# A change to a kernel

A Trainium2 kernel in raw Bass. Each change is traced through the code before it is run; then its result is given, and at the end why.

## The inputs

From the reference program:

~~~python
kernel_name = 'mk_adj_preln_d1_adj_r2_cb8bfc'
_drawn_inputs = setup_inputs
def setup_inputs(seed: int=0):
    np.random.seed(seed)
    _w = jnp.asarray
    def _rec_inputs():
        import jax
        import jax.numpy as jnp
        _gk = jax.random.key(seed)
        x = -0.0002928 + 1 * jax.random.normal(jax.random.fold_in(_gk, 1), (4096, 256), jnp.float32)
        _a = jax.random.bernoulli(jax.random.fold_in(_gk, 2), 0.000976562, (4096, 4096))
        adj = _a.astype(jnp.int32)
        return (x, adj)
    x, adj = _rec_inputs()
    def _L0_gnn_setup():
        import jax, jax.numpy as jnp
        import numpy as np
        N_X, N_NEIGH, D_IN, D_HID, D_OUT = (4096, 4096, 256, 32, 128)
        NEG_BIG = -9000000000000000.0
        key = jax.random.key(seed)
        ks = jax.random.split(key, 16)
        s_in = 1.0 / np.sqrt(D_IN)
        s_hid = 1.0 / np.sqrt(D_HID)
        return {'x': jax.random.normal(ks[0], (N_X, D_IN), jnp.float32), 'neigh': jax.random.normal(ks[1], (N_NEIGH, D_IN), jnp.float32), 'adj': jax.random.randint(ks[2], (N_X, N_NEIGH), 0, 2, jnp.int32), 'Wx1': jax.random.uniform(ks[3], (D_IN, D_HID), jnp.float32, -s_in, s_in), 'bx1': jnp.zeros((D_HID,), jnp.float32), 'Wx2': jax.random.uniform(ks[4], (D_HID, D_HID), jnp.float32, -s_hid, s_hid), 'bx2': jnp.zeros((D_HID,), jnp.float32), 'Wn1': jax.random.uniform(ks[5], (D_IN, D_HID), jnp.float32, -s_in, s_in), 'bn1': jnp.zeros((D_HID,), jnp.float32), 'Wn2': jax.random.uniform(ks[6], (D_HID, D_HID), jnp.float32, -s_hid, s_hid), 'bn2': jnp.zeros((D_HID,), jnp.float32), 'Wv': jax.random.uniform(ks[7], (D_IN, D_OUT), jnp.float32, -s_in, s_in), 'bv': jnp.zeros((D_OUT,), jnp.float32), 'Wfx': jax.random.uniform(ks[8], (D_IN, D_OUT), jnp.float32, -s_in, s_in), 'bfx': jnp.zeros((D_OUT,), jnp.float32)}
    _L0_gnn_all = _L0_gnn_setup()
    _L0_gnn_in = {k: v for k, v in _L0_gnn_all.items() if k in ('neigh', 'Wx1', 'bx1', 'Wx2', 'bx2', 'Wn1', 'bn1', 'Wn2', 'bn2', 'Wv', 'bv', 'Wfx', 'bfx')}
    del _L0_gnn_all
    return {'x': x, 'adj': adj, 'L0_gnn_neigh': _L0_gnn_in['neigh'], 'L0_gnn_Wx1': _L0_gnn_in['Wx1'], 'L0_gnn_bx1': _L0_gnn_in['bx1'], 'L0_gnn_Wx2': _L0_gnn_in['Wx2'], 'L0_gnn_bx2': _L0_gnn_in['bx2'], 'L0_gnn_Wn1': _L0_gnn_in['Wn1'], 'L0_gnn_bn1': _L0_gnn_in['bn1'], 'L0_gnn_Wn2': _L0_gnn_in['Wn2'], 'L0_gnn_bn2': _L0_gnn_in['bn2'], 'L0_gnn_Wv': _L0_gnn_in['Wv'], 'L0_gnn_bv': _L0_gnn_in['bv'], 'L0_gnn_Wfx': _L0_gnn_in['Wfx'], 'L0_gnn_bfx': _L0_gnn_in['bfx']}
def setup_inputs(seed=0):
    import zlib
    import numpy as np
    out = dict(_drawn_inputs(seed))
    spreads = {'L0_gnn_bx1': (0.0, 2.0),
     'L0_gnn_bx2': (0.0, 0.585),
     'L0_gnn_bn1': (0.0, 2.0),
     'L0_gnn_bn2': (0.0, 2.0),
     'L0_gnn_bv': (0.0, 0.1),
     'L0_gnn_bfx': (0.0, 0.1)}
    factors = {'L0_gnn_Wx1': 8.0, 'L0_gnn_Wx2': 8.0, 'L0_gnn_Wn1': 8.0, 'L0_gnn_Wn2': 8.0}
    for name, (base, spread) in spreads.items():
        noise = np.random.default_rng([zlib.crc32(name.encode()), seed]).standard_normal(out[name].shape)
        drawn = base * np.exp(spread * noise) if base else spread * noise
        out[name] = jnp.asarray(drawn.astype(out[name].dtype))
    for name, factor in factors.items():
        out[name] = (out[name] * factor).astype(out[name].dtype)
    return out
~~~

## The kernel

This version passes the check below. Parts that the changes do not touch are left out, as marked.

~~~python
import concourse.bass as bass
from concourse import mybir
from contextlib import ExitStack
def preln_gnn(nc, x, adj, neigh, Wx1, bx1, Wx2, bx2, Wn1, bn1, Wn2, bn2, Wv, bv, Wfx, bfx, out):
    f32, bf16, f16, i32, u32 = (mybir.dt.float32, mybir.dt.bfloat16, mybir.dt.float16, mybir.dt.int32,
                                mybir.dt.uint32)
    ALU = mybir.AluOpType
    ACT = mybir.ActivationFunctionType
    AX = mybir.AxisListType
    P = 128
    N, D = x.shape
    M = neigh.shape[0]
    H = Wx1.shape[1]
    DO = Wv.shape[1]
    KD = D // P
    R = 4
    G = N // (P * R)
    NT = N // P
    GW = P * R
    TW = DO + H
    MC = M // P
    Q = M // 512
    BIG = float(2 ** 100)
    EPS = 1e-5
    NQ = 4
    QW = M // NQ
    QP = QW + 8
    S = NQ * 8
    SS = S + 1
    C = 5
    E = C * P
    NONE = 8192
    assert N == M and KD == 2
    x_v = x.rearrange("(g p r) d -> g p r d", p=P, r=R)
# ... lines 35 to 39 left out
    with ctx:
        def sb(name, shape, dt=f32):
            return ctx.enter_context(nc.sbuf_tensor(name, shape, dt))
        def sem(name):
            return ctx.enter_context(nc.semaphore(name))
        table = nc.dram_tensor("table", (M + 1, TW), f32).ap()
# ... lines 46 to 49 left out
        before = sb("before", [P, P], bf16)
# ... lines 51 to 87 left out
        xright = sb("xright", [P, NT, DO])
# ... lines 89 to 101 left out
        hitsum = sb("hitsum", [P, C])
        index = [sb(f"index{r}", [P, C], u32) for r in range(R)]
# ... lines 104 to 121 left out
        L = adjt[2][:].rearrange("p q w -> p (q w)")[:, 0:M].bitcast(f32)
        masked = adjt[3][:].rearrange("p q w -> p (q w)")[:, 0:M // 2].bitcast(bf16)
        naT = shared[0:H, :]
        V = xright
# ... lines 126 to 128 left out
        PT = [rowsT[1][:, k, :] for k in range(2)]
# ... lines 130 to 136 left out
        bankA = ctx.enter_context(nc.psum_tensor("bankA", [P, 1024], f32))
        bankB = ctx.enter_context(nc.psum_tensor("bankB", [P, 1024], f32))
        bankC = ctx.enter_context(nc.psum_tensor("bankC", [P, 1024], f32))
        bankD = ctx.enter_context(nc.psum_tensor("bankD", [P, 512], f32))
        bankF = ctx.enter_context(nc.psum_tensor("bankF", [P, 512], f32))
# ... lines 142 to 150 left out
        psProbT = bankC[:, 0:E]
        psOut = bankF[:, 0:DO]
        psCheck = bankD[:, 480:480 + NT]
        psMean = bankD[0:1, 384:384 + DO]
        dbank = [bankA[:, 0:512], bankA[:, 512:1024], bankB[:, 0:512], bankB[:, 512:1024], bankF[:]]
        weights_loaded = sem("weights_loaded")
        NVC = 8 + R
        NPC = 5 + R
        NWL = 12
# ... lines 160 to 177 left out
        vsum_added = sem("vsum_added")
        mean_ready = sem("mean_ready")
        vmean_copied = sem("vmean_copied")
        mean_stored = sem("mean_stored")
        stats_ready = sem("stats_ready")
        var_ready = sem("var_ready")
        vareps_ready = sem("vareps_ready")
        rstd_ready = sem("rstd_ready")
        shift_ready = sem("shift_ready")
        h_ready = sem("h_ready")
        xbias_ready = sem("xbias_ready")
        xright_loaded = sem("xright_loaded")
        adj_loaded = [sem(f"adj_loaded{r}") for r in range(R)]
        quarter_found = sem("quarter_found")
        adj_summed = sem("adj_summed")
        valid_ready = sem("valid_ready")
        value_ready = sem("value_ready")
        scanned = sem("scanned")
        spare_valid = sem("spare_valid")
        spare_cum = sem("spare_cum")
        total_ready = sem("total_ready")
        ends_ready = sem("ends_ready")
        end_copied = sem("end_copied")
        columns_ready = sem("columns_ready")
        places_ready = sem("places_ready")
        diff_made = sem("diff_made")
        diffs_copied = sem("diffs_copied")
        passed_ready = sem("passed_ready")
        picked = sem("picked")
        entries_copied = sem("entries_copied")
        hits_summed = sem("hits_summed")
        index_ready = sem("index_ready")
        gathered = [sem(f"gathered{r}") for r in range(R)]
        xat_ready = [sem(f"xat_ready{r}") for r in range(R)]
        colsT_made = sem("colsT_made")
        colsT_copied = sem("colsT_copied")
        scored = sem("scored")
# ... lines 215 to 243 left out
        d_xres = sem("d_xres")
        d_right = sem("d_right")
        d_stored = sem("d_stored")
        pe_gate, dve_gate, pool_gate = sem("pe_gate"), sem("dve_gate"), sem("pool_gate")
        def ahead(g, r):
            return g + r // R, r % R
        def through(t):
            return t + 1 + R
        def group_through(g):
            return g + 2
        def halves_through(g, half):
            return 2 * g + half + 3
        def group_exists(g):
            return not isinstance(g, int) or 0 <= g < G
        EARLY = -6
        LISTS, ATTENTION, BOTH = "l", "a", "la"
        def early(g, r):
            return isinstance(g, int) and R * g + r < R
        SEARCH = 3 * G
        PER_STEP = -(-2 * R * NQ // (SEARCH // 2 - 1))
        def quarters(k):
            return range(min(PER_STEP * k, 2 * R * NQ), min(PER_STEP * (k + 1), 2 * R * NQ))
        def group(g):
            return slice(R * g, R * (g + 1)) if isinstance(g, int) else bass.ds(R * g, R)
        def pair(g, half):
            t = R * g + R // 2 * half
            return slice(t, t + R // 2) if isinstance(g, int) else bass.ds(t, R // 2)
        def column(t):
            return slice(t, t + 1) if isinstance(t, int) else bass.ds(t, 1)
        def step_of(step, first, last):
            for t in range(first, last + 1):
                step(t // R, t % R)
        def exists(g, r):
            return not isinstance(g, int) or 0 <= R * g + r < NT
        block = ctx.enter_context(nc.Block())
        @block.sync
        def _(sp):
            def load(dst, src):
                sp.dma_start(dst, src).then_inc(weights_loaded, 16)
            for s, a, b_, c, d_ in (("n", Wn1, Wn2, Wv, bn1), ("x", Wx1, Wx2, Wfx, bx1)):
                load(w1[s][:], a.rearrange("(k p) h -> p k h", p=P))
# ... lines 285 to 291 left out
            for r in range(R):
                if r >= 2:
                    sp.wait_ge(nb.hidden, r - 1)
                sp.dma_start(adjt[r][:, :, 0:QW], adj_q[0, :, r]).then_inc(adj_loaded[r], 16)
            def adj_loads(g):
                for r in range(R):
                    t = R * g + r
                    sp.wait_ge(quarter_found, NQ * (t + 1))
                    sp.wait_ge(adj_summed, 2 * (t + 1) + 1)
                    sp.dma_start(adjt[r][:, :, 0:QW], adj_q[g + 1, :, r]).then_inc(adj_loaded[r], 16)
            with sp.Fori(0, 2) as g:
                adj_loads(g)
            adj_loads(2)
            with sp.Fori(0, G) as g:
                sp.dma_start(xright[:, bass.ds(R * g, R), :], x_v[g, :, :, DO:D]).then_inc(xright_loaded, 16)
            adj_loads(3)
            with sp.Fori(4, G - 1) as g:
                adj_loads(g)
            with sp.Fori(0, G) as g:
                sp.wait_ge(result_ready, through(R * g + R - 1))
                sp.dma_start(out_v[g, :, :, DO:D], xright[:, bass.ds(R * g, R), :]).then_inc(result_stored, 16)
            sp.wait_ge(result_stored, 16 * G)
            sp.wait_ge(flag_ready, 1)
            incomplete = sp.value_load(flag[0:1, 0:1], min_val=0, max_val=1)
            with sp.If(incomplete != 0):
                for b in range(2):
                    sp.wait_ge(xs.stored[b], 16 * (G // 2 + 1))
                sp.dma_start(V[:], tab_r[:, :, 0:DO]).then_inc(d_table, 16)
                sp.dma_start(na, tab_r[:, :, DO:TW]).then_inc(d_table, 16)
                for r in range(2):
                    sp.dma_start(d_adjt[r], adj_v[0, :, r, :]).then_inc(d_adj[r], 16)
                def dense_loads(g, last):
                    sp.wait_ge(d_right, R * g + 1)
                    sp.dma_start(xres[:], x_v[g, :, :, DO:D]).then_inc(d_xres, 16)
                    for r in range(2, R):
                        sp.wait_ge(d_mask, R * g + r - 1)
                        sp.dma_start(d_adjt[r % 2], adj_v[g, :, r, :]).then_inc(d_adj[r % 2], 16)
                    for r in range(0 if last else 2):
                        sp.wait_ge(d_mask, R * g + r + 3)
                        sp.dma_start(d_adjt[r], adj_v[g + 1, :, r, :]).then_inc(d_adj[r], 16)
                with sp.Fori(0, G - 1) as g:
                    dense_loads(g, False)
                dense_loads(G - 1, True)
        @block.gpsimd
        def _(pool):
            for b in range(2):
                pool.dma_start(rows[b][:], n_v[b]).then_inc(nb.rows_loaded[b], 16)
            def fill(t, v):
                nc.gpsimd.memset(t, v).then_inc(filled, 1)
                nfilled[0] += 1
            nfilled = [0]
            def select(m, op, fill_, base, mult=1, step=-1, n=P):
                pool.wait_ge(filled, nfilled[0])
                nc.gpsimd.affine_select(out=m, in_=m, compare_op=op, fill=fill_, base=base,
                                        pattern=[[step, n]], channel_multiplier=mult).then_inc(filled, 1)
                nfilled[0] += 1
            fill(ident[:], 0.0)
# ... lines 349 to 367 left out
            def numbers():
                pool.wait_ge(filled, nfilled[0])
                nc.gpsimd.memset(maskrow[:, 0:1], 0.0).then_inc(consts_ready, 1)
                nc.gpsimd.iota(colno[:], pattern=[[1, E]], base=0, channel_multiplier=0,
                               allow_small_or_imprecise_dtypes=True).then_inc(consts_ready, 1)
                nc.gpsimd.iota(colid[:], pattern=[[P, C]], base=1, channel_multiplier=1,
                               allow_small_or_imprecise_dtypes=True).then_inc(consts_ready, 1)
                nc.gpsimd.memset(halfneg[:], -0.5).then_inc(consts_ready, 1)
                nc.gpsimd.memset(vmean[:], 0.0).then_inc(consts_ready, 1)
                for r in range(R):
                    nc.gpsimd.memset(cols[r], 0.0).then_inc(consts_ready, 1)
            def reload(j, b, src):
                pool.wait_ge(nb.transposed, 2 * (j + 1))
                pool.dma_start(rows[b][:], src).then_inc(nb.rows_loaded[b], 16)
            def add_values(j, b):
                pool.wait_ge(nb.wide_copied, j + 2)
                pool.wait_ge(vsum_added, j + 2)
                nc.gpsimd.tensor_tensor(vsum[:], vsum[:], tab[b][:, :, 0:DO], ALU.add).then_inc(vsum_added, 1)
            def rstds(j):
                pool.wait_ge(var_ready, R * (j + 1))
                pool.wait_ge(shift_ready, j + 1)
                pool.sem_inc(pool_gate, 1)
                nc.gpsimd.tensor_scalar(vareps[:], meanvar[:, :, 1], EPS, None, ALU.add).then_inc(vareps_ready, 1)
                pool.wait_ge(vareps_ready, j + 1)
                pool.wait_ge(h_ready, R * j + 1)
                nc.gpsimd.tensor_tensor(rstd[:], vareps[:], halfneg[:], ALU.pow).then_inc(rstd_ready, 1)
            def biases(j, b, it):
                pool.wait_ge(xs.rows_loaded[b], 16 * (it + 1))
                if j >= 2:
                    pool.wait_ge(xs.wide_copied, j)
                nc.gpsimd.tensor_tensor(xbias[b][:], rows[b][:, :, 0:DO],
                                        bfb[:].unsqueeze(1).to_broadcast([P, R, DO]),
                                        ALU.add).then_inc(xbias_ready, 1)
            def gather(g, r):
                t = R * g + r
                pool.wait_ge(index_ready, through(t))
                pool.wait_ge(summed_up, through(t - R))
                pool.sem_inc(pool_gate, 1)
                for c in range(C):
                    nc.gpsimd.indirect_dma_start(cols[r][:, c, :], None, table[:, :],
                                                 bass.IndirectOffsetOnAxis(ap=index[r][:, c:c + 1], axis=0),
                                                 bounds_check=M, oob_is_err=False).then_inc(gathered[r], 16)
# ... lines 410 to 444 left out
        def _(pe):
            def transposes(sd, j, src):
                for k, copied in enumerate((sd.T0_copied, sd.T1_copied)):
                    pe.wait_ge(copied, j + 1)
                    for r in range(R):
                        last = nc.tensor.transpose(psT[k][:, r * P:(r + 1) * P], src[:, r, k * P:(k + 1) * P], ident[:])
                    last.then_inc(sd.transposed, 1)
            def hidden(sd, j, b):
                pe.wait_ge(sd.T0_copied, j + 2)
                pe.wait_ge(sd.T1_copied, j + 2)
                pe.wait_ge(sd.tanh_ready, j + 1)
                for k in range(KD):
                    last = nc.tensor.matmul(psH[0:H, :], w1[sd.name][:, k, :], rowsT[b][:, k, :],
                                            start=k == 0, stop=k == KD - 1)
                last.then_inc(sd.hidden, 1)
            def wide(sd, j, b):
                pe.wait_ge(sd.wide_copied, j + 1)
                for r in range(R):
                    for k in range(KD):
                        last = nc.tensor.matmul(psW[b][:, r * DO:(r + 1) * DO], rowsT[b][:, k, r * P:(r + 1) * P],
                                                ww[sd.name][:, k, :], start=k == 0, stop=k == KD - 1)
                last.then_inc(sd.wide, 1)
            def second_n(j, b):
                pe.wait_ge(nb.tanh_ready, j + 2)
                pe.wait_ge(nb.second_copied, j + 1)
                pe.sem_inc(pe_gate, 1)
                for r in range(R):
                    last = nc.tensor.matmul(psS[b][:, r * H:(r + 1) * H], tanhT[:, r * P:(r + 1) * P], w2["n"][:],
                                            start=True, stop=True)
                last.then_inc(nb.second, 1)
            def second_x(j, b):
                pe.wait_ge(xs.tanh_ready, j + 2)
                pe.wait_ge(xs.second_copied, j + 1)
                pe.sem_inc(pe_gate, 1)
                nc.tensor.matmul(psS[b][0:H, :], w2["x"][:], tanhT[:], start=True, stop=True).then_inc(xs.second, 1)
            for s in (picked, colsT_made, scored, probT_made, summed_up):
                pe.sem_inc(s, R)
            pe.sem_inc(ends_ready, 1)
# ... lines 483 to 487 left out
            def neigh_group(j, b, nxt, last):
                hidden(nb, j, b)
                if not last:
                    pe.wait_ge(nb.rows_loaded[1 - b], nxt)
                    transposes(nb, j + 1, rows[1 - b])
                wide(nb, j, b)
                second_n(j, b)
            with pe.Fori(0, G // 2 - 1) as it:
                for b in range(2):
                    neigh_group(2 * it + b, b, 16 * (it + 1 + b), False)
# ... lines 498 to 505 left out
            last.then_inc(mean_ready, 1)
            pe.wait_ge(nb.wide_copied, G + 1)
            pe.wait_ge(nb.second_copied, G + 1)
            def x_group(j, b, last):
                hidden(xs, j, b)
                if not last:
                    pe.wait_ge(h_ready, R * (j + 2) + 1)
                    transposes(xs, j + 1, hgrp)
                wide(xs, j, b)
                second_x(j, b)
            def ends(g):
                pe.wait_ge(total_ready, group_through(g))
                pe.wait_ge(hits_summed, C * through(R * g - 1))
                pe.sem_inc(pe_gate, 1)
                nc.tensor.matmul(psStart, before[:], total[:], start=True, stop=True)
                nc.tensor.matmul(psEnd, upto[:], total[:], start=True, stop=True).then_inc(ends_ready, 1)
            def diff(g, half):
                pe.wait_ge(places_ready, group_through(g))
                pe.wait_ge(end_copied, group_through(g))
                pe.wait_ge(hits_summed, C * through(R * (g - 1) + 2 * half + 3))
                pe.sem_inc(pe_gate, 1)
                nc.tensor.matmul(psDiff, nextdiff[:], places[:, pair(g, half), :], start=True, stop=True).then_inc(diff_made, 1)
            def pick(g, r):
                t = R * g + r
                pe.wait_ge(passed_ready, through(t))
                pe.wait_ge(diffs_copied, halves_through(g, r // 2))
                pe.wait_ge(hits_summed, C * through(t - 1))
                for c in range(C):
                    nc.tensor.matmul(psPick[:, c, :], passed[r][:, c * P:(c + 1) * P], diffs[:, t, :], start=True, stop=False)
                    nc.tensor.matmul(psPick[:, c, :], firstrow[:], places[:, t, :], start=False, stop=False)
                    last = nc.tensor.matmul(psPick[:, c, :], firstrow[:], quarter[:], start=False, stop=True)
                last.then_inc(picked, 1)
            def turn_cols(g, r):
                t = R * g + r
                pe.wait_ge(gathered[r], 16 * C * (g + 1))
                pe.wait_ge(colsT_copied, through(t - 1))
                for c in range(C):
                    last = nc.tensor.transpose(bankA[0:H, c * P:(c + 1) * P], cols[r][:, c, DO:TW], ident[:])
                last.then_inc(colsT_made, 1)
            def scores(g, r):
                t = R * g + r
                pe.wait_ge(colsT_copied, through(t))
                pe.wait_ge(xat_ready[r], 16 * (g + 1))
                pe.wait_ge(leaky_ready, through(t - 1))
                for a, b in ((0, 512), (512, E)):
                    nc.tensor.matmul(psScore[:, a:b], maskrow[:], onesb[:, 0:b - a], start=True, stop=False)
                    nc.tensor.matmul(psScore[:, a:b], maskdiff[:], passed[r][:, a:b], start=False, stop=False)
                    last = nc.tensor.matmul(psScore[:, a:b], xat[r][:], colsT[:, a:b], start=False, stop=True)
                last.then_inc(scored, 1)
            def turn_probs(g, r):
                t = R * g + r
                pe.wait_ge(exp_ready, through(t))
                pe.wait_ge(probT_copied, through(t - 1))
                for c in range(C):
                    last = nc.tensor.transpose(psProbT[:, c * P:(c + 1) * P], prob[r % 2][:, c * P:(c + 1) * P], ident[:])
                last.then_inc(probT_made, 1)
            def mix(g, r):
                t = R * g + r
                pe.wait_ge(probT_copied, through(t))
                pe.wait_ge(result_ready, through(t - 1))
                for c in range(C):
                    last = nc.tensor.matmul(psOut, probT[:, c * P:(c + 1) * P], cols[r][:, c, 0:DO],
                                            start=c == 0, stop=c == C - 1)
                last.then_inc(summed_up, 1)
            def step(g, r, parts=BOTH):
                t1, t2, t4 = ahead(g, r + 1), ahead(g, r + 2), ahead(g, r + 4)
                if LISTS in parts and r % 2 == 0 and group_exists(g + 1):
                    diff(g + 1, r // 2)
                if ATTENTION in parts and exists(*t1):
                    scores(*t1)
                if LISTS in parts and exists(*t4):
                    pick(*t4)
                if ATTENTION in parts and exists(g, r):
                    turn_probs(g, r)
                if ATTENTION in parts and exists(*t2):
                    turn_cols(*t2)
                if LISTS in parts and r == R - 1 and group_exists(g + 2):
                    ends(g + 2)
                if ATTENTION in parts and exists(g, r):
                    mix(g, r)
            for j in range(G + EARLY):
                x_group(j, j % 2, False)
            pe.wait_ge(vmean_copied, 1)
            pe.wait_ge(consts_ready, NPC)
            for j in range(G + EARLY, G):
                x_group(j, j % 2, j == G - 1)
                step(*ahead(0, j - G), LISTS)
            pe.wait_ge(xs.wide_copied, G + 1)
            pe.wait_ge(xs.second_copied, G + 1)
            for t in (-2, -1):
                step(*ahead(0, t), ATTENTION)
            with pe.Fori(0, 2) as it:
                for k in range(SEARCH // 2):
                    step(*ahead(SEARCH // 2 // R * it, k))
            step_of(step, SEARCH, NT - 4)
            pe.wait_ge(hits_summed, C * through(NT - 1))
            pe.wait_ge(check_step, 3)
            nc.tensor.matmul(psCheck, onesf[:], slots[:], start=True, stop=True).then_inc(check_sum, 1)
# ... lines 604 to 608 left out
            incomplete = pe.value_load(flag[0:1, 0:1], min_val=0, max_val=1)
            with pe.If(incomplete != 0):
                pe.wait_ge(result_ready, through(NT - 1))
                pe.wait_ge(d_table, 32)
# ... lines 613 to 618 left out
                pe.wait_ge(d_naT_copied, Q)
                with pe.Fori(0, G) as g:
                    pe.wait_ge(d_xag, g + 1)
                    for r in range(R):
# ... lines 623 to 629 left out
                        def weights_T(u):
                            pe.wait_ge(d_pt[u % 2], (Q // 2) * t + u // 2 + 1)
                            for c in range(4):
                                last = nc.tensor.transpose(dbank[2 + u % 2][:, c * P:(c + 1) * P],
                                                           L[:, (4 * u + c) * P:(4 * u + c + 1) * P], ident[:])
                            last.then_inc(d_xpose, 1)
# ... lines 636 to 647 left out
        def _(act):
# ... lines 649 to 652 left out
            for b in range(2):
                act.sem_inc(nb.stored[b], 16)
                act.sem_inc(xs.stored[b], 16)
            def add_up(g, r, half):
                if half == 0:
                    act.wait_ge(adj_loaded[r], 16 * (g + 1))
                act.wait_ge(adj_summed, 2 * (R * g + r) + half + 1)
                nc.scalar.activation(sink[:], adjt[r][:, 2 * half:2 * half + 2, 0:QW], ACT.Relu,
                                     accum_out=adjsum[:, R * g + r, half:half + 1]).then_inc(adj_summed, 1)
            def copy_T0(sd, j):
                act.wait_ge(sd.transposed, 2 * j + 1)
                nc.scalar.activation(rowsT[j % 2][:, 0, :], psT[0], ACT.Copy).then_inc(sd.T0_copied, 1)
            def tanh(sd, j):
                act.wait_ge(sd.hidden, j + 1)
                nc.scalar.activation(tanhT[:], psH[0:H, :], ACT.Tanh, bias=b1[sd.name][:]).then_inc(sd.tanh_ready, 1)
            def normalise(j):
                act.wait_ge(shift_ready, j + 2)
                if j > 0:
                    act.wait_ge(xs.transposed, 2 * j)
                for i in range(R):
                    nc.scalar.activation(hgrp[:, i, :], rows[j % 2][:, i, :], ACT.Relu, scale=rstd[:, i:i + 1],
                                         bias=shift[:, i:i + 1]).then_inc(h_ready, 1)
            copy_T0(nb, 0)
            act.wait_ge(weights_loaded, 16 * NWL)
            for j in range(G):
                g, r = j // R, j % R
                if j >= G - 2:
                    act.wait_ge(nb.transposed, 2 * (j + 1))
                    act.dma_start(rows[j % 2][:], x_v[j % 2]).then_inc(xs.rows_loaded[j % 2], 16)
                tanh(nb, j)
                if j + 1 < G:
# ... lines 684 to 693 left out
            def copy_colsT(g, r):
                t = R * g + r
                act.wait_ge(colsT_made, through(t))
                act.wait_ge(scored, through(t - 1))
                nc.scalar.activation(colsT[:], psColsT, ACT.Copy).then_inc(colsT_copied, 1)
            def negative_part(g, r):
                t = R * g + r
                act.wait_ge(scored, through(t))
                act.wait_ge(leaky_ready, through(t - 1))
                nc.scalar.activation(neg, psScore, ACT.Relu, scale=-0.99).then_inc(neg_ready, 1)
            def exponentials(g, r):
                t = R * g + r
                act.wait_ge(nmax_ready, through(t))
                act.wait_ge(sinv_ready, through(t - 2))
                nc.scalar.activation(prob[r % 2][:], prob[r % 2][:], ACT.Exp, bias=snmax[r % 2][:],
                                     accum_out=ssum[r % 2][:]).then_inc(exp_ready, 1)
            def copy_probT(g, r):
                t = R * g + r
                act.wait_ge(probT_made, through(t))
                act.wait_ge(summed_up, through(t - 1))
                nc.scalar.activation(probT[:], psProbT, ACT.Copy).then_inc(probT_copied, 1)
            def copy_entries(g, r):
                t = R * g + r
                act.wait_ge(picked, through(t))
                act.wait_ge(hits_summed, C * through(t - 1))
                nc.scalar.activation(entries[:], psPick[:, :, SS:2 * SS], ACT.Copy).then_inc(entries_copied, 1)
            def load_xat(g, r):
                t = R * g + r
                act.wait_ge(scored, through(t - R))
                if isinstance(g, int) and g == 0:
                    act.wait_ge(xs.second_copied, 2)
                act.dma_start(xat[r][:], xaT[:, bass.ds(t * P, P)]).then_inc(xat_ready[r], 16)
            def step(g, r, sums=(), parts=BOTH):
                t1, t2, t4, t5 = ahead(g, r + 1), ahead(g, r + 2), ahead(g, r + 4), ahead(g, r + 5)
                if ATTENTION in parts and exists(*t1):
                    negative_part(*t1)
                if LISTS in parts and exists(*t4):
                    copy_entries(*t4)
                if (LISTS if early(*t5) else ATTENTION) in parts and exists(*t5):
                    load_xat(*t5)
                if ATTENTION in parts and exists(g, r):
                    copy_probT(g, r)
                if ATTENTION in parts and exists(*t2):
                    copy_colsT(*t2)
                if ATTENTION in parts and exists(*t1):
                    exponentials(*t1)
                for half in sums:
                    add_up(*half)
            def reload(j):
                act.wait_ge(xbias_ready, j + 1)
                act.wait_ge(h_ready, R * (j + 1) + 1)
                act.dma_start(rows[j % 2][:], x_v[j + 2]).then_inc(xs.rows_loaded[j % 2], 16)
            reload(0)
            for j in range(G):
                g, r = (G + j) // R, j % R
                tanh(xs, j)
                if j == 0:
                    act.wait_ge(mean_ready, 1)
                    act.wait_ge(consts_ready, NPC)
                    nc.scalar.activation(vmean[:, 0:DO], psMean, ACT.Copy).then_inc(vmean_copied, 1)
                    act.wait_ge(vmean_copied, 1)
                    act.dma_start(table[M:M + 1, :], vmean[:]).then_inc(mean_stored, 16)
# ... lines 756 to 766 left out
                act.wait_ge(xs.wide_copied, j + 2)
                act.dma_start(out_v[j, :, :, 0:DO], left[j % 2][:]).then_inc(xs.stored[j % 2], 16)
                if j >= G + EARLY:
                    step(*ahead(0, j - G), parts=LISTS)
# ... lines 771 to 782 left out
            with act.If(incomplete != 0):
                act.sem_inc(d_pt[0], 1)
                act.sem_inc(d_stored, 16)
                with act.Fori(0, G) as g:
                    nc.scalar.activation(xag[:], xaT[:, bass.ds(g * GW, GW)], ACT.Copy).then_inc(d_xag, 1)
                    for r in range(R):
                        t = R * g + r
# ... lines 790 to 800 left out
                    act.wait_ge(result_stored, 16 * G)
                    act.dma_start(out_v[g, :, :, DO:D], right[:]).then_inc(d_stored, 16)
                act.wait_ge(d_stored, 16 * (G + 1))
        @block.vector
        def _(dve):
# ... lines 806 to 818 left out
            def find(g, r, q):
                if q == 0:
                    dve.wait_ge(adj_loaded[r], 16 * (g + 1))
                    if r == 0:
                        dve.wait_ge(valid_ready, g + 1)
                        dve.wait_ge(value_ready, g + 1)
                    dve.sem_inc(dve_gate, 1)
                nc.vector.max_index(found[:, r, 8 * q:8 * q + 8], ones_i[:], adjt[r][:, q, :]).then_inc(quarter_found, 1)
            def keep(g):
                dve.wait_ge(quarter_found, NQ * R * (g + 1))
                nc.vector.tensor_scalar(valid[:, group(g), 0:S], found[:], float(QW), None, ALU.is_lt).then_inc(valid_ready, 1)
                nc.vector.tensor_scalar(places[:, group(g), SS:SS + S], found[:], -1.0, None, ALU.mult).then_inc(value_ready, 1)
            def copy_T1(sd, j):
                dve.wait_ge(sd.transposed, 2 * j + 2)
                nc.vector.tensor_copy(rowsT[j % 2][:, 1, :], psT[1]).then_inc(sd.T1_copied, 1)
            def moments(j):
                dve.wait_ge(xs.rows_loaded[j % 2], 16 * (j // 2 + 1))
                for i in range(R):
                    nc.vector.bn_stats(stats[:, i, :], rows[j % 2][:, i, :]).then_inc(stats_ready, 1)
                dve.wait_ge(stats_ready, R * (j + 1))
                for i in range(R):
                    nc.vector.bn_aggr(meanvar[:, i, :], stats[:, i, :]).then_inc(var_ready, 1)
            def shifts(j):
                dve.wait_ge(rstd_ready, j + 1)
                dve.wait_ge(var_ready, R * (j + 1))
                if j > 0:
                    dve.wait_ge(h_ready, R * j + 1)
                nc.vector.scalar_tensor_tensor(shift[:], meanvar[:, :, 0], -1.0, rstd[:], ALU.mult,
                                               ALU.mult).then_inc(shift_ready, 1)
            dve.sem_inc(valid_ready, 1)
            dve.sem_inc(value_ready, 1)
# ... lines 850 to 852 left out
            for j in range(G):
# ... lines 854 to 864 left out
                nc.vector.tensor_tensor(tab[b][:, :, 0:DO], psW[b].rearrange("p (r d) -> p r d", r=R),
                                        bvb[:].unsqueeze(1).to_broadcast([P, R, DO]), ALU.add).then_inc(nb.wide_copied, 1)
                dve.wait_ge(nb.second, j + 1)
                nc.vector.tensor_tensor(tab[b][:, :, DO:TW], psS[b][:, 0:R * H].rearrange("p (r d) -> p r d", r=R),
                                        b2n[:].unsqueeze(1).to_broadcast([P, R, H]), ALU.add).then_inc(nb.second_copied, 1)
                find(g, r, 2)
                if j == G - 2:
# ... lines 872 to 878 left out
            def count(g):
                dve.wait_ge(valid_ready, group_through(g))
                dve.wait_ge(end_copied, group_through(g - 1))
                dve.wait_ge(columns_ready, group_through(g - 1))
                flat = slice(R * SS * g, R * SS * (g + 1)) if isinstance(g, int) else bass.ds(R * SS * g, R * SS)
                nc.vector.tensor_tensor_scan(cum[:].rearrange("p r s -> p (r s)"), restart[:].rearrange("p r s -> p (r s)"),
                                             valid[:].rearrange("p t s -> p (t s)")[:, flat], 0.0, ALU.mult, ALU.add).then_inc(scanned, 1)
                dve.wait_ge(scanned, group_through(g))
                nc.vector.tensor_scalar(total[:], cum[:, :, S - 1], 1.0, None, ALU.max).then_inc(total_ready, 1)
                nc.vector.tensor_scalar(cum[:, :, S], cum[:, :, S - 1], 1.0, None, ALU.max).then_inc(spare_cum, 1)
                nc.vector.tensor_scalar(valid[:, group(g), S], cum[:, :, S - 1], 0.0, None, ALU.is_equal).then_inc(spare_valid, 1)
            def place(g):
                dve.wait_ge(ends_ready, group_through(g))
                dve.wait_ge(spare_cum, group_through(g))
                dve.wait_ge(spare_valid, group_through(g))
                nc.vector.tensor_tensor(cum[:], cum[:], psStart.unsqueeze(2).to_broadcast([P, R, SS]),
                                        ALU.add).then_inc(columns_ready, 1)
                nc.vector.tensor_copy(end[:, group(g)], psEnd).then_inc(end_copied, 1)
                dve.wait_ge(value_ready, group_through(g))
                dve.wait_ge(columns_ready, group_through(g))
                nc.vector.tensor_tensor(places[:, group(g), 0:SS], cum[:], valid[:, group(g), :], ALU.mult).then_inc(places_ready, 1)
            def copy_diffs(g, half):
                dve.wait_ge(diff_made, halves_through(g, half))
                nc.vector.tensor_copy(diffs[:, pair(g, half), :],
                                      psDiff.rearrange("p (r s) -> p r s", r=R // 2)).then_inc(diffs_copied, 1)
            def pass_by(g, r):
                t = R * g + r
                dve.wait_ge(end_copied, group_through(g))
                dve.wait_ge(scored, through(t - R))
                nc.vector.tensor_scalar(passed[r][:], colno[:], end[:, column(t)], None, ALU.is_ge).then_inc(passed_ready, 1)
            def list_up(g, r):
                t = R * g + r
                dve.wait_ge(entries_copied, through(t))
                for c in range(C):
                    nc.vector.scalar_tensor_tensor(hit[:, c, :], psPick[:, c, 0:SS], colid[:, c:c + 1], entries[:, c, :],
                                                   ALU.is_equal, ALU.mult,
                                                   accum_out=hitsum[:, c:c + 1]).then_inc(hits_summed, 1)
                dve.wait_ge(hits_summed, C * through(t))
                dve.wait_ge(colsT_made, through(t - R))
                nc.vector.tensor_scalar(index[r][:], hitsum[:], -1.0, float(NONE), ALU.mult, ALU.add).then_inc(index_ready, 1)
            def leaky(g, r):
                t = R * g + r
                b = r % 2
                dve.wait_ge(neg_ready, through(t))
                dve.wait_ge(probT_made, through(t - 2))
                dve.sem_inc(dve_gate, 1)
                nc.vector.tensor_tensor_reduce(out=prob[b][:], in0=psScore, in1=neg, scale=1.0, scalar=-3.0e38,
                                               op0=ALU.add, op1=ALU.max, accum_out=smax[b][:]).then_inc(leaky_ready, 1)
                dve.wait_ge(leaky_ready, through(t))
                nc.vector.tensor_scalar(snmax[b][:], smax[b][:], -1.0, None, ALU.mult).then_inc(nmax_ready, 1)
            def invert(g, r):
                t = R * g + r
                dve.wait_ge(exp_ready, through(t))
                dve.wait_ge(result_ready, through(t - 2))
                nc.vector.reciprocal(sinv[r % 2][:], ssum[r % 2][:]).then_inc(sinv_ready, 1)
            def result(g, r):
                t = R * g + r
                dve.wait_ge(sinv_ready, through(t))
                dve.wait_ge(summed_up, through(t))
                nc.vector.scalar_tensor_tensor(xright[:, t, :], psOut, sinv[r % 2][:], xright[:, t, :], ALU.mult,
                                               ALU.add).then_inc(result_ready, 1)
            def step(g, r, finds=(), parts=BOTH):
                t1, t4, t5 = ahead(g, r + 1), ahead(g, r + 4), ahead(g, r + 5)
                def search(part):
                    for z, place_, q in finds[part:part + 1]:
                        find(z, place_, q)
                        if place_ == R - 1 and q == NQ - 1:
                            keep(z)
                if LISTS in parts and r % 2 == 0 and group_exists(g + 1):
                    copy_diffs(g + 1, r // 2)
                search(0)
                if ATTENTION in parts and exists(*t1):
                    leaky(*t1)
                if LISTS in parts and exists(*t4):
                    list_up(*t4)
                search(1)
                if LISTS in parts and r == R - 1 and group_exists(g + 2):
                    place(g + 2)
                if (LISTS if early(*t5) else ATTENTION) in parts and exists(*t5):
                    pass_by(*t5)
                if ATTENTION in parts and exists(g, r):
                    invert(g, r)
                    result(g, r)
                search(2)
                if LISTS in parts and r == R - 2 and group_exists(g + 2):
                    count(g + 2)
            dve.wait_ge(consts_ready, NPC)
            for j in range(G):
                g, r, b = (G + j) // R, j % R, j % 2
                find(g, r, 0)
                if j + 1 < G:
                    copy_T1(xs, j + 1)
                if j + 2 < G:
                    moments(j + 2)
                find(g, r, 1)
                dve.wait_ge(xs.wide, j + 1)
                dve.wait_ge(xbias_ready, j + 1)
                dve.wait_ge(xs.stored[b], 16 * (j // 2 + 1))
                nc.vector.tensor_tensor(left[b][:], psW[b].rearrange("p (r d) -> p r d", r=R), xbias[b][:],
                                        ALU.add).then_inc(xs.wide_copied, 1)
                if j + 2 < G:
                    shifts(j + 2)
                find(g, r, 2)
                find(g, r, 3)
                if r == R - 1:
                    keep(g)
                if j >= G + EARLY:
                    step(*ahead(0, j - G), parts=LISTS)
            dve.wait_ge(xright_loaded, 16 * G)
            for t in (-2, -1):
                step(*ahead(0, t), parts=ATTENTION)
            with dve.Fori(0, 2) as it:
                for k in range(SEARCH // 2):
                    finds = [(*ahead(G // 2 + 2 * it, n // NQ), n % NQ) for n in quarters(k)]
                    step(*ahead(SEARCH // 2 // R * it, k), finds)
            step_of(step, SEARCH, SEARCH)
            dve.wait_ge(valid_ready, G + 1)
            nc.vector.tensor_reduce(counts[:], valid[:, :, 0:S], AX.X, ALU.add).then_inc(check_step, 1)
            dve.wait_ge(adj_summed, 2 * NT + 1)
            nc.vector.tensor_tensor(sums[:], adjsum[:, :, 0], adjsum[:, :, 1], ALU.add).then_inc(check_step, 1)
            dve.wait_ge(check_step, 2)
            nc.vector.tensor_scalar(slots[:], counts[:], 1.0, None, ALU.max).then_inc(check_step, 1)
            nc.vector.tensor_tensor(bad[:, 0, :], sums[:], counts[:], ALU.not_equal).then_inc(check_step, 1)
            step_of(step, SEARCH + 1, NT - 4)
            dve.wait_ge(check_sum, 1)
            nc.vector.tensor_scalar(bad[:, 1, :], psCheck, float(E), None, ALU.is_gt).then_inc(check_step, 1)
            dve.wait_ge(check_step, 5)
            nc.vector.tensor_reduce(badsum[:], bad[:], AX.XY, ALU.add).then_inc(check_step, 1)
            step_of(step, NT - 3, NT - 3)
            dve.wait_ge(check_sum, 2)
# ... lines 1009 to 1011 left out
            incomplete = dve.value_load(flag[0:1, 0:1], min_val=0, max_val=1)
            with dve.If(incomplete != 0):
                dve.sem_inc(d_leaky, 2)
                dve.sem_inc(d_pt[1], 1)
                dve.sem_inc(d_right, 1)
                dve.sem_inc(d_rinv, 1)
                for q in range(Q):
                    dve.wait_ge(d_naT, q + 1)
                    nc.vector.tensor_copy(naT[:, q * 512:(q + 1) * 512], dbank[q % 2][0:H, :]).then_inc(d_naT_copied, 1)
                with dve.Fori(0, G) as g:
                    for r in range(R):
                        t = R * g + r
                        dve.wait_ge(d_adj[r % 2], 32 * g + 16 * (r // 2) + 16)
                        nc.vector.tensor_scalar(masked, d_adjt[r % 2], 0.0, -BIG, ALU.is_le, ALU.mult).then_inc(d_mask, 1)
                        for q in range(Q):
                            dve.wait_ge(d_neg, Q * t + q + 1)
# ... lines 1028 to 1034 left out
                        dve.wait_ge(d_rmax, t + 1)
                        nc.vector.tensor_scalar(nmax[:], rmax[:], -1.0, None, ALU.mult).then_inc(d_nmax, 1)
                        for u in range(1, Q, 2):
                            dve.wait_ge(d_xpose, Q * t + u + 1)
# ... lines 1039 to 1046 left out
                        nc.vector.scalar_tensor_tensor(right[:, r, :], dbank[4][:, 0:DO], rinv[:], xres[:, r, :],
                                                       ALU.mult, ALU.add).then_inc(d_right, 1)
_INS = ["x", "adj"] + ["L0_gnn_" + n for n in
        ("neigh", "Wx1", "bx1", "Wx2", "bx2", "Wn1", "bn1", "Wn2", "bn2", "Wv", "bv", "Wfx", "bfx")]
def kernel(**inputs):
# ... lines 1052 to 1056 left out
    for name in _INS:
        a = np.ascontiguousarray(inputs[name])
        arrays[name] = a
        args.append(nc.dram_tensor(name, a.shape, mybir.dt.from_np(a.dtype), kind="ExternalInput").ap())
    args.append(nc.dram_tensor("out", arrays["x"].shape, mybir.dt.float32, kind="ExternalOutput").ap())
# ... lines 1062 to 1064 left out
~~~

## The check

Each version is built for the chip and then run in the instruction-level simulator with its race detector on. The run must end, and the outputs must be finite and agree with the reference within bounds. A version can fail by a data race, a semaphore race, a deadlock, NaN or inf, wrong values, a read of memory that it has not written, or a refusal by the build. The simulator fills memory that was never written with NaN and refuses most reads of bytes that still belong to an earlier tile.

## Change 1, to the kernel above

~~~diff
--- before.py
+++ after.py
@@ -187,6 +187,7 @@
         h_ready = sem("h_ready")
         xbias_ready = sem("xbias_ready")
         xright_loaded = sem("xright_loaded")
+        xright_rest_loaded = sem("xright_rest_loaded")
         adj_loaded = [sem(f"adj_loaded{r}") for r in range(R)]
         quarter_found = sem("quarter_found")
         adj_summed = sem("adj_summed")
@@ -253,16 +254,18 @@
             return g + 2
         def halves_through(g, half):
             return 2 * g + half + 3
+        def half_of(g, r):
+            return (g + 1, 1) if r == 1 else (g + 2, 0)
         def group_exists(g):
             return not isinstance(g, int) or 0 <= g < G
-        EARLY = -6
+        EARLY = -7
         LISTS, ATTENTION, BOTH = "l", "a", "la"
         def early(g, r):
             return isinstance(g, int) and R * g + r < R
         SEARCH = 3 * G
-        PER_STEP = -(-2 * R * NQ // (SEARCH // 2 - 1))
+        BUSY = SEARCH // 2 - 2
         def quarters(k):
-            return range(min(PER_STEP * k, 2 * R * NQ), min(PER_STEP * (k + 1), 2 * R * NQ))
+            return range(2 * R * NQ * k // BUSY, 2 * R * NQ * (k + 1) // BUSY) if k < BUSY else ()
         def group(g):
             return slice(R * g, R * (g + 1)) if isinstance(g, int) else bass.ds(R * g, R)
         def pair(g, half):
@@ -302,9 +305,11 @@
             with sp.Fori(0, 2) as g:
                 adj_loads(g)
             adj_loads(2)
-            with sp.Fori(0, G) as g:
+            with sp.Fori(0, 2) as g:
                 sp.dma_start(xright[:, bass.ds(R * g, R), :], x_v[g, :, :, DO:D]).then_inc(xright_loaded, 16)
             adj_loads(3)
+            with sp.Fori(2, G) as g:
+                sp.dma_start(xright[:, bass.ds(R * g, R), :], x_v[g, :, :, DO:D]).then_inc(xright_rest_loaded, 16)
             with sp.Fori(4, G - 1) as g:
                 adj_loads(g)
             with sp.Fori(0, G) as g:
@@ -515,20 +520,22 @@
                 second_x(j, b)
             def ends(g):
                 pe.wait_ge(total_ready, group_through(g))
-                pe.wait_ge(hits_summed, C * through(R * g - 1))
+                pe.wait_ge(hits_summed, C * through(R * g - 2))
                 pe.sem_inc(pe_gate, 1)
                 nc.tensor.matmul(psStart, before[:], total[:], start=True, stop=True)
                 nc.tensor.matmul(psEnd, upto[:], total[:], start=True, stop=True).then_inc(ends_ready, 1)
             def diff(g, half):
                 pe.wait_ge(places_ready, group_through(g))
-                pe.wait_ge(end_copied, group_through(g))
-                pe.wait_ge(hits_summed, C * through(R * (g - 1) + 2 * half + 3))
+                pe.wait_ge(hits_summed, C * through(R * g + 2 * half - 1))
                 pe.sem_inc(pe_gate, 1)
                 nc.tensor.matmul(psDiff, nextdiff[:], places[:, pair(g, half), :], start=True, stop=True).then_inc(diff_made, 1)
             def pick(g, r):
                 t = R * g + r
                 pe.wait_ge(passed_ready, through(t))
                 pe.wait_ge(diffs_copied, halves_through(g, r // 2))
+                if r == R - 1 and group_exists(g + 1):
+                    pe.wait_ge(end_copied, group_through(g + 1))
+                    pe.wait_ge(columns_ready, group_through(g + 1))
                 pe.wait_ge(hits_summed, C * through(t - 1))
                 for c in range(C):
                     nc.tensor.matmul(psPick[:, c, :], passed[r][:, c * P:(c + 1) * P], diffs[:, t, :], start=True, stop=False)
@@ -569,8 +576,6 @@
                 last.then_inc(summed_up, 1)
             def step(g, r, parts=BOTH):
                 t1, t2, t4 = ahead(g, r + 1), ahead(g, r + 2), ahead(g, r + 4)
-                if LISTS in parts and r % 2 == 0 and group_exists(g + 1):
-                    diff(g + 1, r // 2)
                 if ATTENTION in parts and exists(*t1):
                     scores(*t1)
                 if LISTS in parts and exists(*t4):
@@ -579,8 +584,10 @@
                     turn_probs(g, r)
                 if ATTENTION in parts and exists(*t2):
                     turn_cols(*t2)
-                if LISTS in parts and r == R - 1 and group_exists(g + 2):
+                if LISTS in parts and r == R - 2 and group_exists(g + 2):
                     ends(g + 2)
+                if LISTS in parts and r % 2 == 1 and group_exists(half_of(g, r)[0]):
+                    diff(*half_of(g, r))
                 if ATTENTION in parts and exists(g, r):
                     mix(g, r)
             for j in range(G + EARLY):
@@ -906,16 +913,18 @@
                 dve.wait_ge(end_copied, group_through(g))
                 dve.wait_ge(scored, through(t - R))
                 nc.vector.tensor_scalar(passed[r][:], colno[:], end[:, column(t)], None, ALU.is_ge).then_inc(passed_ready, 1)
-            def list_up(g, r):
-                t = R * g + r
-                dve.wait_ge(entries_copied, through(t))
-                for c in range(C):
+            def list_up(g, r, part):
+                t = R * g + r
+                if part == 0:
+                    dve.wait_ge(entries_copied, through(t))
+                for c in ((0,), range(1, C), ())[part]:
                     nc.vector.scalar_tensor_tensor(hit[:, c, :], psPick[:, c, 0:SS], colid[:, c:c + 1], entries[:, c, :],
                                                    ALU.is_equal, ALU.mult,
                                                    accum_out=hitsum[:, c:c + 1]).then_inc(hits_summed, 1)
-                dve.wait_ge(hits_summed, C * through(t))
-                dve.wait_ge(colsT_made, through(t - R))
-                nc.vector.tensor_scalar(index[r][:], hitsum[:], -1.0, float(NONE), ALU.mult, ALU.add).then_inc(index_ready, 1)
+                if part == 2:
+                    dve.wait_ge(hits_summed, C * through(t))
+                    dve.wait_ge(colsT_made, through(t - R))
+                    nc.vector.tensor_scalar(index[r][:], hitsum[:], -1.0, float(NONE), ALU.mult, ALU.add).then_inc(index_ready, 1)
             def leaky(g, r):
                 t = R * g + r
                 b = r % 2
@@ -924,6 +933,9 @@
                 dve.sem_inc(dve_gate, 1)
                 nc.vector.tensor_tensor_reduce(out=prob[b][:], in0=psScore, in1=neg, scale=1.0, scalar=-3.0e38,
                                                op0=ALU.add, op1=ALU.max, accum_out=smax[b][:]).then_inc(leaky_ready, 1)
+            def negate(g, r):
+                t = R * g + r
+                b = r % 2
                 dve.wait_ge(leaky_ready, through(t))
                 nc.vector.tensor_scalar(snmax[b][:], smax[b][:], -1.0, None, ALU.mult).then_inc(nmax_ready, 1)
             def invert(g, r):
@@ -944,23 +956,31 @@
                         find(z, place_, q)
                         if place_ == R - 1 and q == NQ - 1:
                             keep(z)
-                if LISTS in parts and r % 2 == 0 and group_exists(g + 1):
-                    copy_diffs(g + 1, r // 2)
                 search(0)
                 if ATTENTION in parts and exists(*t1):
                     leaky(*t1)
                 if LISTS in parts and exists(*t4):
-                    list_up(*t4)
+                    list_up(*t4, part=0)
+                if ATTENTION in parts and exists(*t1):
+                    negate(*t1)
+                if LISTS in parts and exists(*t4):
+                    list_up(*t4, part=1)
+                if ATTENTION in parts and exists(g, r):
+                    invert(g, r)
                 search(1)
-                if LISTS in parts and r == R - 1 and group_exists(g + 2):
+                if LISTS in parts and exists(*t4):
+                    list_up(*t4, part=2)
+                if LISTS in parts and r == R - 2 and group_exists(g + 2):
                     place(g + 2)
+                if LISTS in parts and r % 2 == 1 and group_exists(half_of(g, r)[0]):
+                    copy_diffs(*half_of(g, r))
                 if (LISTS if early(*t5) else ATTENTION) in parts and exists(*t5):
                     pass_by(*t5)
+                search(2)
                 if ATTENTION in parts and exists(g, r):
-                    invert(g, r)
                     result(g, r)
-                search(2)
-                if LISTS in parts and r == R - 2 and group_exists(g + 2):
+                search(3)
+                if LISTS in parts and r == R - 3 and group_exists(g + 2):
                     count(g + 2)
             dve.wait_ge(consts_ready, NPC)
             for j in range(G):
@@ -984,12 +1004,14 @@
                     keep(g)
                 if j >= G + EARLY:
                     step(*ahead(0, j - G), parts=LISTS)
-            dve.wait_ge(xright_loaded, 16 * G)
+            dve.wait_ge(xright_loaded, 16 * 2)
             for t in (-2, -1):
                 step(*ahead(0, t), parts=ATTENTION)
             with dve.Fori(0, 2) as it:
                 for k in range(SEARCH // 2):
                     finds = [(*ahead(G // 2 + 2 * it, n // NQ), n % NQ) for n in quarters(k)]
+                    if k == 2 * R:
+                        dve.wait_ge(xright_rest_loaded, 16 * (G - 2))
                     step(*ahead(SEARCH // 2 // R * it, k), finds)
             step_of(step, SEARCH, SEARCH)
             dve.wait_ge(valid_ready, G + 1)
~~~

### Trace

1. The hunks, in order.
 - New semaphore `xright_rest_loaded`.
 - `half_of` is added, `EARLY` goes from -6 to -7, and `quarters` spreads 32 finds over `BUSY` = 10 steps.
 - SP loads xright groups 0 and 1, then runs `adj_loads(3)`, then loads groups 2 to 7 on the new semaphore.
 - PE `ends`, `diff` and `pick` get changed waits on `hits_summed`, `end_copied` and `columns_ready`. `ends` moves to r=2, and `diff` moves to odd r, after `turn_cols`.
 - DVE `list_up` is split in three and `negate` leaves `leaky`. `invert`, `result`, `copy_diffs`, `place` and `count` move.
 - The xright wait is split, with the rest at k=8.

2. Finds. The constants are G=8, R=4, SEARCH=24, BUSY=10. `quarters` gives [0,3), [3,6), [6,9), [9,12), [12,16), [16,19), [19,22), [22,25), [25,28), [28,32), then nothing. The longest has four, and `search(0)` to `search(3)` consume four, so none is dropped. Group 4 ends with n=15 at t=4, group 5 with n=31 at t=9, group 6 at t=16 and group 7 at t=21.

3. Does `count` meet its input? It runs at r=1: count(0) at t=-7 and count(1) at t=-3, then 2, 3, 4 at t=1, 5, 9 and 5, 6, 7 at t=13, 17, 21. keep(4) is at t=4, keep(5) at t=9 and keep(6) at t=16. The tightest is keep(7) at t=21, issued in `search(3)`, with count(7) behind it in the same step. count(0) at j=1 uses group 0, found in the earlier phase, whose keep lines are partly left out. The sequence is complete.

4. `place(g)` and `ends(g)` share step 4g-6, and count(g) is at 4g-7. `ends` waits for `C * through(R*g-2)`, the lists up to tile 4g-2. At step 4g-6 the pick just issued is tile (4g-6)+4 = 4g-2, so the wait covers exactly the last pick. For g=0 it asks 15, below the 20 that `through(-1)` stands for. DVE reaches both parts of that `list_up` before `place`, so no cycle forms.

5. `diff` order: t=-7 names (-1,1), which does not exist. Then t=-5 gives (0,0), t=-3 (0,1), t=-1 (1,0), t=1 (1,1); t=23 gives (7,0), t=25 (7,1), and t=27 names group 8, skipped. `copy_diffs` uses the same function, so `halves_through` values arrive in order. pick(0,0) is at t=-4 and pick(0,2) at t=-2, each one step after its half. The wait `through(R*g+2*half-1)` is tile t+4 in both cases (t=-3: tile 1), again the pick issued just before.

6. PSUM bank. The definitions of psPick, psDiff, psStart and psEnd are left out; assume one bank, where any PE write must be ordered against ACT and DVE reads.
 - After `place(g+2)` at r=2 the next PE write is pick(g+1,3), which now waits `end_copied` and `columns_ready` for group g+2.
 - The diff behind it inherits both.
 - At even r the pick waits `diffs_copied` for the half just copied, which also orders `ends`.
 - ACT `copy_entries` waits for `picked`, so its reads follow the DVE reads through the pick.
 - `ends(g)` after `place(g-1)` is ordered because count(g) waits on both of that place's semaphores.

7. Prologue exception: at t=-5 pick(-1,3) does not exist, so diff(0,0) has lost its direct `end_copied` wait. Can it write while DVE still copies psEnd? It waits for `places_ready`, and `place` issues columns, then the `end` copy, then places. The places instruction waits on `columns_ready` but not on `end_copied`. The remaining order is DVE's own: the Trainium skill calls the VectorE queue strict FIFO, yet says an instruction that is not held may start early. The end copy is 4 elements per partition; places covers 4*33 = 132 and increments only on completion.

8. A test of that order in unchanged lines: `index[r]` reads `hitsum`, and the next tile's `list_up` overwrites `hitsum` without waiting for `index_ready`. Likewise `shifts(j)` reads `meanvar`, and `moments(j+1)` shows no wait on `shift_ready`. So an earlier DVE read followed by a later DVE write is covered there by a wait that follows from a DVE instruction issued between them: `stats_ready` for `meanvar`, and `passed_ready` through `picked` and `entries_copied` for `hitsum`. This supports the order for one engine's read, where a wait counts a later instruction of that engine. It does not fully settle a PE write that sees only the later instruction's semaphore. This stays the main doubt.

9. Other DVE moves. ACT's `exponentials(t+1)` needs `nmax_ready`, now behind `list_up` part 0. Part 0 needs `entries_copied(t+4)`, issued by ACT before `exponentials`, from a pick that needs `passed`, diffs, end and columns values of earlier steps and `hits_summed(t+3)`. No cycle. `invert(t)` needs `exp_ready(t)` from step t-1. `result(t)` stays after `invert`. Part 2 waits for all five sums before writing `index`, so the RAW guard remains.

10. `pass_by(t+5)` for a new group comes at r=3, one step after its `place`. `pick` at r=3 waits for a place one step earlier. pick(7,3) skips the wait because group 8 does not exist.

11. xright: tiles 0 to 7 use groups 0 and 1, two DMAs and a wait of 32, the full count. Tile 8 is at k=8 of the first trip, after a wait of 96 = 16*6 for all six others. Can SP be stuck in `adj_loads(3)`? That needs tile 15 found, done at j=7, and summed. DVE itself needs the resulting loads for find(4,3) at t=4, so reaching t=8 shows the rest was reachable. On trip two the wait is already met.

12. find(5,0) is now first in step 5 (n=16, `search(0)`), and its load needs ACT's sums of tile 16. The main-loop ACT sums are left out. Eight tiles have 16 halves per 12-step trip, so tile 16 would come in the first steps unless delayed. Whether a left-out line uses the removed `PER_STEP` is not visible either.

13. EARLY=-7 puts the `vmean_copied` wait after x_group(0). ACT copies vmean right after tanh(xs,0), and no printed line there waits for x_group(1). psMean is therefore read before ends(0).

14. Weighing: schedules, counts and aliases close. The riskiest access is diff(0,0) against the psEnd read. It is ordered by `pe.wait_ge(places_ready, group_through(g))` with DVE's program order. A pass is the likelier forecast; a race at that place is the alternative.

Verdict before the run: it passes the check (chance of passing: 70 in 100).

### Result

The version passed the check.

## Why change 1 passed

A near version deadlocked:

~~~text
DeadlockException: Deadlock detected!
simulate(): machine quiescent with 5 timeline(s) still parked — deadlock:
  Core 0: DVE waits for an instruction of its own.
  The program has branches, so an instruction said to be still to come may never run.
  Core 0: DVE is stuck at I-6287 (FusedRegOps, just before kernel.py:836): quarter_found (Sem147) is 79 and must be >= 80. DVE I-4858 (MaxIndex, kernel.py:833) adds 1 on each pass of its loop, and DVE is stuck in that loop at I-6287; 31 more instructions would add to it.
[cut]
~~~

From that version to this one:

~~~diff
--- before.py
+++ after.py
@@ -977,8 +977,8 @@
                 if (LISTS if early(*t5) else ATTENTION) in parts and exists(*t5):
                     pass_by(*t5)
-                search(3)
+                search(2)
                 if ATTENTION in parts and exists(g, r):
                     result(g, r)
-                search(2)
+                search(3)
                 if LISTS in parts and r == R - 3 and group_exists(g + 2):
                     count(g + 2)
~~~

The easiest break is the order of the four finds in a step. `keep(z)` runs when `search` meets tile `R - 1`, quarter `NQ - 1`, and it starts with `dve.wait_ge(quarter_found, NQ * R * (g + 1))`. That wait holds only if every earlier find stands ahead of it on DVE.

With `BUSY` = 10, steps 0 to 3 carry three finds each and step 4 carries n = 12 to 15. The near version issued `search(3)` before `result` and `search(2)` after it. At step 4 the count was 64 from groups 0 to 3, plus 12 from the first steps, plus n = 12, 13 and 15: 79. `keep(4)` then asked for 16*5 = 80, while find n = 14 stood behind it on the same queue. The message says this: DVE waits for itself and `quarter_found` "is 79 and must be >= 80".

Here `search(2)` stands before `result` and `search(3)` after it, so n = 14 precedes n = 15 and `keep(4)`. Step 9 of each trip, n = 28 to 31, is kept in order the same way. The rule comes from the code: an in-order queue cannot wait for its own later instruction. The message confirms it.

The trace in hindsight. The forecast was right. Steps 2 and 3 decided the search part, but only by counting: "`search(0)` to `search(3)` consume four" shows that none is dropped, not that they are issued in ascending order, which is what separates this version from the deadlock.

Step 8 is false in "unchanged lines": the `hitsum` read into `index[r]` is in the change, moved under `if part == 2`; the `meanvar` pair is unchanged.

Step 6 assumed the left-out bank definitions, and step 12 rested on left-out ACT sums. The result settles step 12's doubt and, for the simulator only, step 7's doubt about diff(0,0) and the psEnd read. Whether that order holds on a chip is not run.

To carry over. When work on an in-order queue is cut into numbered parts and spread over a step, check that the parts are issued in ascending order at the first step with a full set, and that a wait inside the last part counts only increments issued before it.
